# Filler matmuls between the small row-layer products of the tensor engine's tail

A Trainium2 kernel in raw Bass, reviewed for correctness before it was run.

## The reference

~~~python
import numpy as np
import jax
import jax.numpy as jnp
def _softmax(x, axis=-1):
    return jax.nn.softmax(x, axis=axis)
def _gelu(x):
    return jax.nn.gelu(x, approximate=True)
def _silu(x):
    return jax.nn.silu(x)
def _sigmoid(x):
    return jax.nn.sigmoid(x)
def _layernorm(x, axis=-1, eps=1e-05):
    m = jnp.mean(x, axis=axis, keepdims=True)
    v = jnp.var(x, axis=axis, keepdims=True)
    return (x - m) / jnp.sqrt(v + eps)
def _scatter_add(tgt, idx, src, axis=0):
    return tgt.at[idx].add(src)
def _segment_sum(src, seg, n):
    return jax.ops.segment_sum(src, seg, n)
kernel_name = 'mk_gnn_preln_d1_gnn_r32_28278c'
def setup_inputs(seed: int=0):
    np.random.seed(seed)
    _w = jnp.asarray
    def _rec_inputs():
        import jax
        import jax.numpy as jnp
        _gk = jax.random.key(seed)
        x = -0.0003929 + 0.9999 * jax.random.normal(jax.random.fold_in(_gk, 1), (1024, 512), jnp.float32)
        _s = jax.random.randint(jax.random.fold_in(_gk, 2), (16384,), 0, 1024, jnp.int32)
        _d = jax.random.randint(jax.random.fold_in(_gk, 3), (16384,), 0, 1024, jnp.int32)
        _loop = jnp.arange(1024, dtype=jnp.int32)
        src = jnp.concatenate([_s, _d, _loop])
        dst = jnp.concatenate([_d, _s, _loop])
        _o = jnp.argsort(dst, stable=True)
        src = src[_o]
        dst = dst[_o]
        edge_weight = jax.random.uniform(jax.random.fold_in(_gk, 13), (33792,), jnp.float32, 0.0, 0.999999)
        return (x, src, dst, edge_weight)
    x, src, dst, edge_weight = _rec_inputs()
    def _L0_gnn_setup():
        import jax, jax.numpy as jnp
        import numpy as np
        N = 1024
        E = 16384
        D = 512
        G = 512
        key = jax.random.key(seed)
        ks = jax.random.split(key, 16)
        inp = {'feat': jax.random.normal(ks[0], (N, D), jnp.float32), 'src': jax.random.randint(ks[1], (E,), 0, N, jnp.int32), 'dst': jax.random.randint(ks[2], (E,), 0, N, jnp.int32), 'adj_vals': jax.random.uniform(ks[3], (E,), jnp.float32), 'graph_ids': jnp.arange(N, dtype=jnp.int32) // (N // G), 'W0': jax.random.normal(ks[4], (D, D), jnp.float32) * 0.05, 'b0': jnp.zeros((D,), jnp.float32), 'W1': jax.random.normal(ks[5], (D, D), jnp.float32) * 0.05, 'b1': jnp.zeros((D,), jnp.float32), 'gW1': jax.random.normal(ks[6], (D, D), jnp.float32) * 0.05, 'gb1': jnp.zeros((D,), jnp.float32), 'gW2': jax.random.normal(ks[7], (D, D), jnp.float32) * 0.05, 'gb2': jnp.zeros((D,), jnp.float32), 'gW3': jax.random.normal(ks[8], (D, D), jnp.float32) * 0.05, 'gb3': jnp.zeros((D,), jnp.float32), 'gWs': jax.random.normal(ks[9], (D, D), jnp.float32) * 0.05, 'gbs': jnp.zeros((D,), jnp.float32)}
        return inp
    _L0_gnn_all = _L0_gnn_setup()
    _L0_gnn_in = {k: v for k, v in _L0_gnn_all.items() if k in ('W0', 'b0', 'W1', 'b1', 'gW1', 'gb1', 'gW2', 'gb2', 'gW3', 'gb3', 'gWs', 'gbs')}
    del _L0_gnn_all
    return {'x': x, 'src': src, 'dst': dst, 'edge_weight': edge_weight, 'L0_gnn_W0': _L0_gnn_in['W0'], 'L0_gnn_b0': _L0_gnn_in['b0'], 'L0_gnn_W1': _L0_gnn_in['W1'], 'L0_gnn_b1': _L0_gnn_in['b1'], 'L0_gnn_gW1': _L0_gnn_in['gW1'], 'L0_gnn_gb1': _L0_gnn_in['gb1'], 'L0_gnn_gW2': _L0_gnn_in['gW2'], 'L0_gnn_gb2': _L0_gnn_in['gb2'], 'L0_gnn_gW3': _L0_gnn_in['gW3'], 'L0_gnn_gb3': _L0_gnn_in['gb3'], 'L0_gnn_gWs': _L0_gnn_in['gWs'], 'L0_gnn_gbs': _L0_gnn_in['gbs']}
def reference(x, src, dst, edge_weight, L0_gnn_W0, L0_gnn_b0, L0_gnn_W1, L0_gnn_b1, L0_gnn_gW1, L0_gnn_gb1, L0_gnn_gW2, L0_gnn_gb2, L0_gnn_gW3, L0_gnn_gb3, L0_gnn_gWs, L0_gnn_gbs):
    import jax
    import jax.numpy as jnp
    def _L0_gnn_ref(feat, src, dst, adj_vals, graph_ids, W0, b0, W1, b1, gW1, gb1, gW2, gb2, gW3, gb3, gWs, gbs):
        import jax, jax.numpy as jnp
        import numpy as np
        N = 1024
        E = 16384
        D = 512
        G = 512
        def gcn(h, W, b, act):
            support = h @ W
            msg = adj_vals[:, None] * support[src]
            agg = jax.ops.segment_sum(msg, dst, num_segments=N)
            return act(agg + b)
        h = gcn(feat, W0, b0, jax.nn.relu)
        h = gcn(h, W1, b1, lambda x: x)
        ones = jnp.ones((N, 1), h.dtype)
        counts = jax.ops.segment_sum(ones, graph_ids, num_segments=G)
        pooled = jax.ops.segment_sum(h, graph_ids, num_segments=G) / counts
        g = jax.nn.sigmoid(pooled)[graph_ids]
        z = jax.nn.relu(g @ gW1 + gb1)
        z = jax.nn.relu(z @ gW2 + gb2)
        z = jax.nn.relu(z @ gW3 + gb3)
        return z + (g @ gWs + gbs)
    batch0 = jnp.zeros((1024,), jnp.int32)
    h = jnp.maximum(_layernorm(x, axis=-1), 0.0)
    x = x + _L0_gnn_ref(h, src, dst, edge_weight, batch0, L0_gnn_W0, L0_gnn_b0, L0_gnn_W1, L0_gnn_b1, L0_gnn_gW1, L0_gnn_gb1, L0_gnn_gW2, L0_gnn_gb2, L0_gnn_gW3, L0_gnn_gb3, L0_gnn_gWs, L0_gnn_gbs)
    return x
_drawn_inputs = setup_inputs
def setup_inputs(seed=0):
    import zlib
    import numpy as np
    out = dict(_drawn_inputs(seed))
    spreads = {'L0_gnn_b0': (0.0, 0.288),
     'L0_gnn_b1': (0.0, 0.8),
     'L0_gnn_gb1': (0.0, 0.1),
     'L0_gnn_gb2': (0.0, 0.1),
     'L0_gnn_gb3': (0.0, 0.1),
     'L0_gnn_gbs': (0.0, 0.1)}
    factors = {'edge_weight': 5.952}
    for name, (base, spread) in spreads.items():
        noise = np.random.default_rng([zlib.crc32(name.encode()), seed]).standard_normal(out[name].shape)
        drawn = base * np.exp(spread * noise) if base else spread * noise
        out[name] = jnp.asarray(drawn.astype(out[name].dtype))
    for name, factor in factors.items():
        out[name] = (out[name] * factor).astype(out[name].dtype)
    return out
~~~

## The kernel before

This version passed the check below.

Parts that the change does not touch are left out, as marked.

~~~python
import concourse.bass as bass
from concourse import mybir
from contextlib import ExitStack
F32 = mybir.dt.float32
BF16 = mybir.dt.bfloat16
I32 = mybir.dt.int32
U32 = mybir.dt.uint32
ALU = mybir.AluOpType
ACT = mybir.ActivationFunctionType
AX_X = mybir.AxisListType.X
F16 = mybir.dt.float16
F32R = mybir.dt.float32r
P = 128
def gnn_block(nc, x, src, dst, edge_weight, W0, b0, W1, b1, gW1, gb1, gW2, gb2, gW3, gb3, gWs, gbs, out):
    N, D = x.shape
    E = src.shape[0]
    MT = N // P
    FT = D // P
    WIN = 8
    NW = N // WIN
    CH = 3
    CAP = CH * P
    KEYS = WIN * MT
    NG = N // P
    NH = 2 * NG
    HD = P // 2
    HC = HD // WIN * CH
    EP = E // P
    BLK = 24
    NB = EP // BLK
    Q = P // FT
    EPS = 1e-5
    TOP = 2.0 ** 14
    TINY = 2.0 ** -100
    SKIP_DVE = 2
    PE_ORDER = [("product", 0), ("build", 6), ("build", 7), ("product", 1), ("build", 8), ("product", 2),
# ... lines 37 to 40 left out
    with ctx:
        def sb(name, shape, dt=F32):
            return ctx.enter_context(nc.sbuf_tensor(name, shape, dt))
        def ps(name, shape, dt=F32):
            return ctx.enter_context(nc.psum_tensor(name, shape, dt))
        def sem(name):
            return ctx.enter_context(nc.semaphore(name))
# ... lines 48 to 74 left out
        S_LO, KEY, W_HI, W_LO = range(4)
# ... lines 76 to 101 left out
        with ExitStack() as early:
            w0_hi = early.enter_context(nc.sbuf_tensor("w0_hi", [P, FT, D], F32R))
            w0_lo = early.enter_context(nc.sbuf_tensor("w0_lo", [P, FT, D], F32R))
            h0t_lo = early.enter_context(nc.sbuf_tensor("h0t_lo", [P, 2, D], F32R))
            sup_all = early.enter_context(nc.sbuf_tensor("sup_all", [P, 2, D], F32))
# ... lines 107 to 150 left out
        NCONST = 6
# ... lines 152 to 552 left out
                root(1)
                sup_high(0)
                h0t_out(2)
                normalise(4)
                sup_high(1)
                h0t_out(3)
                normalise(5)
                for m in range(2, MT):
                    sup_high(m)
                    if m + 2 < MT:
                        h0t_out(m + 2)
                    if m + 4 < MT:
                        normalise(m + 4)
                for i in range(2):
                    for b in range(2):
                        at_high(2 * i + b, i, b, i, False)
                    column_sums(i, i, i == 0)
                with act.Fori(1, NG // 2) as p:
                    for par in range(2):
                        i = 2 * p + par
                        h1_out(i - 2, par)
                        for b in range(2):
                            at_high(2 * i + b, par, b, i)
                        column_sums(i, par)
            h1_out(NG - 2, 0)
            a.activation(col[0:1, 0, 0:1], w_unscale[0:1, :], ACT.Sigmoid).then_inc(s_table, 1)
            h1_out(NG - 1, 1)
            def rows_out(o, n):
                act.wait_ge(s_rowp, n)
                a.activation(rows[:, 0:D // 2], o, ACT.Copy).then_inc(s_rows_a, 1)
            rows_out(ps_a[:, 0, 0, 0:D // 2], 1)
            act.wait_ge(s_colp, 2)
            a.activation(col[:, 1, :], ps_m[:, 1, 0:FT], ACT.Sigmoid, scale=1.0 / N).then_inc(s_col, 1)
            rows_out(ps_g[:, 0, 0:D // 2], 3)
            for half in range(2):
                act.wait_ge(s_rowp, 5 + half)
                a.activation(rows_g[:, half * D // 2:(half + 1) * D // 2], ps_a[:, 1, half, 0:D // 2],
                             ACT.Copy).then_inc(s_rowsg, 1)
            rows_out(ps_a[:, 0, 0, 0:D // 2], 7)
            act.wait_ge(s_finp, 2)
            a.activation(row_s, ps_m[:, 0, :], ACT.Copy).then_inc(s_rowsum, 1)
            rows_out(ps_g[:, 0, 0:D // 2], 9)
        @block.tensor
        def _(pe):
            mm = nc.tensor.matmul
            pe.wait_ge(s_const, NCONST)
            for a in range(2):
                pe.wait_ge(s_below, a + 1)
                for b in range(NB):
                    last = mm(ps_m[:, 0, 3 * a:3 * a + 3], below[:, a, b, :], blk_cols[:, b, :], start=b == 0,
                              stop=b == NB - 1)
            last.then_inc(s_cnt, 1)
            pe.wait_ge(s_diag, 1)
            mm(ps_g[:, 0, 0:P], ones_32[:, :], w_diag[:, :], start=True, stop=True).then_inc(s_wrep, 1)
            pe.wait_ge(s_ok, 1)
            mm(ps_m[:, 1, 0:1], ones_16[:, :], in_order[:, :], start=True, stop=True).then_inc(s_okcnt, 1)
            def transpose_h0(m):
                pe.wait_ge(s_h0, m + 1)
                if m >= 2:
                    pe.wait_ge(s_h0tlo, m - 1)
                for f in range(FT):
                    last = nc.tensor.transpose(ps_m[:, m % 2, f * P:(f + 1) * P], h0[:, m % 2, f * P:(f + 1) * P],
                                               ident[:, :])
                last.then_inc(s_h0tp, 1)
            def support(m):
                def products(h0t, w0, first=False, final=False):
                    for f in range(FT):
                        last = mm(ps_g[:, m % 2, :], h0t[:, m % 2, f * P:(f + 1) * P], w0[:, f, :],
                                  start=first and f == 0, stop=final and f == FT - 1)
                    return last
                pe.wait_ge(s_h0thi, m + 1)
                if m == 0:
                    pe.wait_ge(s_w0hi, FT)
                if m >= 2:
                    pe.wait_ge(s_suphi, 2 * m - 2)
                products(h0t_hi, w0_hi, first=True)
                pe.wait_ge(s_h0tlo, m + 1)
                products(h0t_lo, w0_hi)
                if m == 0:
                    pe.wait_ge(s_w0lo, FT)
                products(h0t_hi, w0_lo, final=True).then_inc(s_supp, 1)
            def transpose_edges(r):
                pe.wait_ge(s_edge, r + 1)
                half = ps_a[:, 0, r // 2, :].bitcast(F16)
                for c in range(CH):
                    o = r % 2 * CAP + c * P
                    last = nc.tensor.transpose(half[:, o:o + P], edge4[:, r, c * P:(c + 1) * P], ident_16[:, :])
                last.then_inc(s_etr, 1)
            def build(h):
                b, par = h % 2, h // 2 % 2
                pe.wait_ge(s_onehot, 2 * h + 2)
                pe.wait_ge(s_wk, 2 * h + 2)
                if h >= 4:
                    pe.wait_ge(s_c, MT * (h // 2 - 1))
                for wdw in range(HC // CH):
                    for c in range(CH):
                        for part in range(2):
                            last = mm(ps_a[:, par, b, wdw * KEYS:(wdw + 1) * KEYS], oh_lo[:, b, wdw * CH + c, :],
                                      wkey[:, b, part, wdw * CH + c, :], start=c == 0 and part == 0,
                                      stop=c == CH - 1 and part == 1)
                last.then_inc(s_built, 1)
            def aggregate(i, par, reused=True):
                pe.wait_ge(s_atlo, 2 * i + 2)
                if reused:
                    pe.wait_ge(s_h1, i - 1)
                o = ps_g[:, par, :]
                mm(o, ones_r[:, :], b0_r[:, 1, :], start=True, stop=False)
                for s in range(MT):
                    mm(o, at_hi[:, par, s, :], sup_hi[:, s, :], start=False, stop=False)
                    mm(o, at_hi[:, par, s, :], sup_lo[:, s, :], start=False, stop=False)
                    last = mm(o, at_lo[:, par, s, :], sup_hi[:, s, :], start=False, stop=s == MT - 1)
                last.then_inc(s_agg, 1)
            def general_build(h, par, b, i, reused):
                if reused:
                    pe.wait_ge(s_c, MT * (i - 1))
                pe.wait_ge(s_gen_f, 2 * h * EP + 2)
                mm(ps_a[:, par, b, :], gen_oh, gen_rhs, start=True, stop=False,
                   skip_group_check=True).then_inc(s_gen_mm, 1)
                with pe.Fori(1, EP) as e:
                    pe.wait_ge(s_gen_f, 2 * h * EP + 2 * e + 2)
                    mm(ps_a[:, par, b, :], gen_oh, gen_rhs, start=False, stop=True,
                       skip_group_check=True).then_inc(s_gen_mm, 1)
                pe.wait_ge(s_gen_mm, (h + 1) * EP + 1)
                pe.sem_inc(s_built, 1)
            pe.wait_ge(s_ident, 5)
            pe.wait_ge(s_start, 2)
            order_reg = pe.value_load(flag[0:1, 0:1], min_val=0, max_val=1)
            pe.wait_ge(s_wrep, 2)
            transpose_h0(0)
            transpose_h0(1)
            with pe.If(order_reg == 1):
                for r in range(4):
                    transpose_edges(r)
                support(0)
                transpose_h0(2)
                support(1)
                transpose_h0(3)
                for m in range(2, MT):
                    support(m)
                    if m + 2 < MT:
                        transpose_h0(m + 2)
                    if m == 2:
                        pe.wait_ge(s_pairs, 4)
                    build(m - 2)
                pe.wait_ge(s_ones, 3 + FT)
                pe.wait_ge(s_b0r, 2)
                pe.wait_ge(s_suplo, MT)
                for step, i in PE_ORDER:
                    if step == "build":
                        build(i)
                    else:
                        aggregate(i, i % 2, i >= 2)
            with pe.Else():
                support(0)
                transpose_h0(2)
                support(1)
                transpose_h0(3)
                for m in range(2, MT):
                    support(m)
                    if m + 2 < MT:
                        transpose_h0(m + 2)
                pe.wait_ge(s_ones, 3 + FT)
                pe.wait_ge(s_b0r, 2)
                pe.wait_ge(s_suplo, MT)
                pe.sem_inc(s_gen_mm, 1)
                for i in range(2):
                    for b in range(2):
                        general_build(2 * i + b, i, b, i, False)
                    aggregate(i, i, False)
                with pe.Fori(1, NG // 2) as p:
                    for par in range(2):
                        i = 2 * p + par
                        for b in range(2):
                            general_build(2 * i + b, par, b, i, True)
                        aggregate(i, par)
            def row_bias(o, bias, unit):
                for half in range(2):
                    mm(o[0:Q, half, 0:D // 2], unit, bias[:, half * D // 2:(half + 1) * D // 2], start=True, stop=False,
                       skip_group_check=True)
            def row_layer(o, k, wt):
                pe.wait_ge(s_rep, k + 1)
                for half in range(2):
                    for f in range(FT):
                        last = mm(o[f * Q:(f + 1) * Q, half, 0:D // 2], rep[:, k, f, :],
                                  wt[:, f, half * D // 2:(half + 1) * D // 2], start=f > 0, stop=True,
                                  skip_group_check=True)
                    last.then_inc(s_rowp, 1)
            def to_column(o, n):
                for half, rows_ready in enumerate((s_rows_a, s_rows_b)):
                    pe.wait_ge(rows_ready, n)
                    for q in range(half * FT // 2, (half + 1) * FT // 2):
                        last = mm(o[:, q:q + 1], rows[:, q * P:(q + 1) * P], sel[:, 0:1], start=True, stop=True)
                last.then_inc(s_colp, 1)
            def keep_warm(bank, n):
                for _ in range(n):
                    mm(bank[:, D // 2:D // 2 + P], ones_16[:, :], iota_16[:, :], start=True, stop=True)
            even, odd = ps_a[:, 0], ps_g
            pe.wait_ge(s_wts, 16 * 8)
            pe.wait_ge(s_c, MT * NG)
            row_bias(even, b_sb["b1"], node_count[:, :])
            pe.wait_ge(s_acc, MT)
            for q in range(FT):
                last = mm(ps_m[:, 0, q:q + 1], acc[:, q * P:(q + 1) * P], ones_32[:, 0:1], start=True, stop=True)
            last.then_inc(s_colp, 1)
            row_layer(even, 0, w_sb["W1"])
            pe.wait_ge(s_h1, NG)
            row_bias(odd, b_sb["gb1"], ones_32[0:1, 0:Q])
            to_column(ps_m[:, 1, 0:FT], 1)
            row_bias(ps_a[:, 1], b_sb["gbs"], ones_32[0:1, 0:Q])
            row_layer(odd, 1, w_sb["gW1"])
            pe.wait_ge(s_gws, 16)
            row_layer(ps_a[:, 1], 1, w_gWs)
            row_bias(even, b_sb["gb2"], ones_32[0:1, 0:Q])
            to_column(ps_m[:, 1, FT:2 * FT], 2)
            row_layer(even, 2, w_sb["gW2"])
            row_bias(odd, b_sb["gb3"], ones_32[0:1, 0:Q])
            for half in range(2):
                if half == 0:
                    pe.wait_ge(s_rowsg, 2)
                else:
                    to_column(ps_m[:, 1, 2 * FT:3 * FT], 3)
                o = slice(half * D // 2, (half + 1) * D // 2)
                mm(ps_m[:, 0, o], sel[:, :], rows_g[:, o], start=True, stop=True).then_inc(s_finp, 1)
            pe.wait_ge(s_gw3, 16)
            row_layer(odd, 3, w_sb["gW3"])
            for half, rows_ready in enumerate((s_rows_a, s_rows_b)):
                pe.wait_ge(rows_ready, 4)
                o = slice(half * D // 2, (half + 1) * D // 2)
                mm(ps_a[:, 1, 0, o], sel[:, :], rows[:, o], start=True, stop=True).then_inc(s_finp, 1)
_INS = ['x', 'src', 'dst', 'edge_weight', 'L0_gnn_W0', 'L0_gnn_b0', 'L0_gnn_W1', 'L0_gnn_b1', 'L0_gnn_gW1',
        'L0_gnn_gb1', 'L0_gnn_gW2', 'L0_gnn_gb2', 'L0_gnn_gW3', 'L0_gnn_gb3', 'L0_gnn_gWs', 'L0_gnn_gbs']
_OUTS = [((1024, 512), 'float32')]
def kernel(**inputs):
    import numpy as _np
    import concourse.bacc as _bacc
    from concourse import mybir as _mybir
    from concourse.bass_utils import run_bass_kernel_spmd as _run
    nc = _bacc.Bacc("TRN2", target_bir_lowering=False, num_devices=1)
    arrays, args = {}, []
    for name in _INS:
        a = _np.ascontiguousarray(inputs[name])
        arrays[f"in_{name}_dram"] = a
        args.append(nc.dram_tensor(f"in_{name}_dram", a.shape, _mybir.dt.from_np(a.dtype), kind="ExternalInput").ap())
    for i, (shape, dtype) in enumerate(_OUTS):
        dt = _mybir.dt.from_np(_np.dtype(dtype))
        args.append(nc.dram_tensor(f"out_{i}_dram", shape, dt, kind="ExternalOutput").ap())
    gnn_block(nc, *args)
    r = _run(nc, [arrays], core_ids=[0])
    return r.results[0]["out_0_dram"]
~~~

## The change

The tail of the kernel is a chain of small row products, and the tensor engine idles while the other engines evacuate, apply the sigmoid and replicate. The change calls the existing helper `keep_warm` at six points in those waits, so that the array stays active and its clock is not throttled before the next `row_layer`. The filler matmuls multiply constants and write columns `D // 2` to `D // 2 + P` of a bank whose results occupy only columns `0:D // 2`. They signal no semaphore.

~~~diff
--- before.py
+++ after.py
@@ -749,22 +749,26 @@
             even, odd = ps_a[:, 0], ps_g
             pe.wait_ge(s_wts, 16 * 8)
             pe.wait_ge(s_c, MT * NG)
             row_bias(even, b_sb["b1"], node_count[:, :])
+            keep_warm(even[:, 0], 12)
             pe.wait_ge(s_acc, MT)
             for q in range(FT):
                 last = mm(ps_m[:, 0, q:q + 1], acc[:, q * P:(q + 1) * P], ones_32[:, 0:1], start=True, stop=True)
             last.then_inc(s_colp, 1)
+            keep_warm(even[:, 0], 8)
             row_layer(even, 0, w_sb["W1"])
             pe.wait_ge(s_h1, NG)
             row_bias(odd, b_sb["gb1"], ones_32[0:1, 0:Q])
             to_column(ps_m[:, 1, 0:FT], 1)
             row_bias(ps_a[:, 1], b_sb["gbs"], ones_32[0:1, 0:Q])
+            keep_warm(odd[:, 0], 4)
             row_layer(odd, 1, w_sb["gW1"])
             pe.wait_ge(s_gws, 16)
             row_layer(ps_a[:, 1], 1, w_gWs)
             row_bias(even, b_sb["gb2"], ones_32[0:1, 0:Q])
             to_column(ps_m[:, 1, FT:2 * FT], 2)
+            keep_warm(even[:, 0], 10)
             row_layer(even, 2, w_sb["gW2"])
             row_bias(odd, b_sb["gb3"], ones_32[0:1, 0:Q])
             for half in range(2):
                 if half == 0:
@@ -772,10 +776,12 @@
                 else:
                     to_column(ps_m[:, 1, 2 * FT:3 * FT], 3)
                 o = slice(half * D // 2, (half + 1) * D // 2)
                 mm(ps_m[:, 0, o], sel[:, :], rows_g[:, o], start=True, stop=True).then_inc(s_finp, 1)
+            keep_warm(odd[:, 0], 8)
             pe.wait_ge(s_gw3, 16)
             row_layer(odd, 3, w_sb["gW3"])
+            keep_warm(even[:, 0], 8)
             for half, rows_ready in enumerate((s_rows_a, s_rows_b)):
                 pe.wait_ge(rows_ready, 4)
                 o = slice(half * D // 2, (half + 1) * D // 2)
                 mm(ps_a[:, 1, 0, o], sel[:, :], rows[:, o], start=True, stop=True).then_inc(s_finp, 1)
~~~

## The check

The check is the build for the chip, then a run in the instruction-level simulator with its race detector on. The run must end, and the outputs must be finite and agree with the reference within bounds. The ways it can end:

A. it passes
B. a data race: two accesses to the same memory (SBUF, PSUM or DRAM) that nothing orders, a PSUM bank conflict among them
C. a semaphore race: a wait that different increments can meet, or an increment or clear that is not ordered with a wait and can change what the wait sees
D. deadlock or hang: instructions wait on each other for ever, whether the build finds the cycle, the simulator stops, or the run times out
E. NaN or inf turns up in an output or on the way
F. wrong values: finite, but they differ from the reference by more than the check allows
G. a read of memory that was never written or still holds another tile's data, or an access out of bounds
H. the build refuses the kernel: no space, an operand or instruction that the hardware rules do not allow, or a check of the builder such as low-precision accumulation
I. the chip stops the program with an error

## The review, before the run

**Accumulation state of `even` and `odd` (least trusted).** `row_bias` opens a group in each half's bank with `mm(o[0:Q, half, 0:D // 2], unit, ..., start=True, stop=False)`. `row_layer` completes it with `start=f > 0`. So the f = 0 product on partitions 0..31 has no start flag and relies on the written bits that the bias matmul set.

`keep_warm` issues `mm(bank[:, D // 2:D // 2 + P], ..., start=True, stop=True)` on all 128 partitions. Its columns 256..383 do not overlap 0..255. By the Trainium skill's "PSUM — Partial Sum Buffer", however, a starting matmul clears the bits of the whole 2 KiB bank on every quadrant it writes. `even[:, 0]` and `odd[:, 0]` are each exactly one bank: 512 fp32.

Trace of the first layer, half 0:
1. `row_bias(even, b_sb["b1"], ...)` sets the bits of columns 0..255 in quadrant 0 and stores the bias.
2. `keep_warm(even[:, 0], 12)` clears those bits and sets only columns 256..383. The bias data stays.
3. After the second call, `keep_warm(even[:, 0], 8)`, `row_layer(even, 0, ...)` at f = 0 finds clear bits and overwrites the bias.

Half 1 is untouched because `even[:, 1]` is another bank.

The same order occurs three more times:
- `row_bias(odd, gb1)`, then `keep_warm(odd[:, 0], 4)`, then `row_layer(odd, 1, ...)`.
- `row_bias(even, gb2)`, then `keep_warm(even[:, 0], 10)`, then `row_layer(even, 2, ...)`.
- `row_bias(odd, gb3)`, then `keep_warm(odd[:, 0], 8)`, then `row_layer(odd, 3, ...)`.

Features 0..255 therefore lose b1, gb1, gb2 and gb3. The gbs bias survives, since no filler goes to `ps_a[:, 1]`. The last call, `keep_warm(even[:, 0], 8)`, follows the last use of `even` and is harmless.

**Does it show in the output?** The pooled values are in the thousands (about 33 edges per node at mean weight 3, over two layers). The sigmoid therefore saturates, and losing b1 may barely matter.

The gb vectors are drawn with spread 0.1. The z layers are about 0.5 to 0.8 per feature before relu. Losing gb3 shifts open output features below 256 by about 0.1. Losing gb1 and gb2 adds roughly 0.07 before relu on every feature. The shift repeats in all 1024 rows, against outputs of order 1. That is several percent, in a kernel that splits operands into high and low parts for accuracy. All values stay finite.

**Bank hazards against ACT and DVE, checked safe.**
- First `even` fillers: `pe.wait_ge(s_c, MT * NG)` precedes them, the same condition that lets `row_bias` take the bank.
- `odd`, 4 fillers: `pe.wait_ge(s_h1, NG)` covers the reads of `ps_g`.
- `even`, 10 fillers: ACT's read after `s_rowp` 1 is closed by `to_column(..., 1)`, which waits for `s_rows_a` 1.
- `odd`, 8 fillers: ACT's read after `s_rowp` 3 is closed by `to_column(..., 2)`.
- Final `even`, 8 fillers: ACT's read after `s_rowp` 7 is closed by `to_column(..., 3)`, run at `half == 1` before it.

**Semaphores.** The fillers increment nothing and wait on nothing. `s_rowp` still reaches 10 and `s_colp` 3, so no new hang or ambiguous wait arises.

**Operands.** `ones_16` already feeds a product with 128 output partitions. `iota_16` is a constant whose definition is not shown. Its name and the P-wide destination suggest a [P, P] 16-bit tile, ready behind `s_const`. The products are finite, and nobody reads columns 256..383 of these banks afterwards.

**Group checking.** `keep_warm` does not pass `skip_group_check=True`, while `row_bias` does. If the tool still tracks the bias group as open, it could object before any value is compared. The bias matmuls opt out of that tracking, so this is the lesser risk.

Chances: A 9%, B 3%, C 1%, D 1%, E 1%, F 76%, G 2%, H 5%, I 2%.

Forecast: F

## The result

The version gave wrong values.

~~~text
output 0 (1024, 512): relative error 5.071e-02 (under 2e-2 is asked for); farthest at (30, 240): 1.898526668548584 for 2.2037110328674316
~~~

## The repair

A later version passed the same check. Against the failing version:

~~~diff
--- before.py
+++ after.py
@@ -600,18 +600,21 @@
                 pe.wait_ge(s_below, a + 1)
                 for b in range(NB):
                     last = mm(ps_m[:, 0, 3 * a:3 * a + 3], below[:, a, b, :], blk_cols[:, b, :], start=b == 0,
                               stop=b == NB - 1)
             last.then_inc(s_cnt, 1)
             pe.wait_ge(s_diag, 1)
             mm(ps_g[:, 0, 0:P], ones_32[:, :], w_diag[:, :], start=True, stop=True).then_inc(s_wrep, 1)
             pe.wait_ge(s_ok, 1)
             mm(ps_m[:, 1, 0:1], ones_16[:, :], in_order[:, :], start=True, stop=True).then_inc(s_okcnt, 1)
+            def keep_warm(bank, n):
+                for _ in range(n):
+                    mm(bank[:, D // 2:D // 2 + P], ones_16[:, :], iota_16[:, :], start=True, stop=True)
             def transpose_h0(m):
                 pe.wait_ge(s_h0, m + 1)
                 if m >= 2:
                     pe.wait_ge(s_h0tlo, m - 1)
                 for f in range(FT):
                     last = nc.tensor.transpose(ps_m[:, m % 2, f * P:(f + 1) * P], h0[:, m % 2, f * P:(f + 1) * P],
                                                ident[:, :])
                 last.then_inc(s_h0tp, 1)
             def support(m):
@@ -672,18 +675,20 @@
                     pe.wait_ge(s_gen_f, 2 * h * EP + 2 * e + 2)
                     mm(ps_a[:, par, b, :], gen_oh, gen_rhs, start=False, stop=True,
                        skip_group_check=True).then_inc(s_gen_mm, 1)
                 pe.wait_ge(s_gen_mm, (h + 1) * EP + 1)
                 pe.sem_inc(s_built, 1)
             pe.wait_ge(s_ident, 5)
             pe.wait_ge(s_start, 2)
             order_reg = pe.value_load(flag[0:1, 0:1], min_val=0, max_val=1)
             pe.wait_ge(s_wrep, 2)
+            pe.wait_ge(s_var, 1)
+            keep_warm(ps_a[:, 0, 0, :], 0)
             transpose_h0(0)
             transpose_h0(1)
             with pe.If(order_reg == 1):
                 for r in range(4):
                     transpose_edges(r)
                 support(0)
                 transpose_h0(2)
                 support(1)
                 transpose_h0(3)
@@ -737,53 +742,50 @@
                                   wt[:, f, half * D // 2:(half + 1) * D // 2], start=f > 0, stop=True,
                                   skip_group_check=True)
                     last.then_inc(s_rowp, 1)
             def to_column(o, n):
                 for half, rows_ready in enumerate((s_rows_a, s_rows_b)):
                     pe.wait_ge(rows_ready, n)
                     for q in range(half * FT // 2, (half + 1) * FT // 2):
                         last = mm(o[:, q:q + 1], rows[:, q * P:(q + 1) * P], sel[:, 0:1], start=True, stop=True)
                 last.then_inc(s_colp, 1)
-            def keep_warm(bank, n):
-                for _ in range(n):
-                    mm(bank[:, D // 2:D // 2 + P], ones_16[:, :], iota_16[:, :], start=True, stop=True)
             even, odd = ps_a[:, 0], ps_g
             pe.wait_ge(s_wts, 16 * 8)
             pe.wait_ge(s_c, MT * NG)
             row_bias(even, b_sb["b1"], node_count[:, :])
-            keep_warm(even[:, 0], 12)
+            keep_warm(ps_a[:, 1, 0], 12)
             pe.wait_ge(s_acc, MT)
             for q in range(FT):
                 last = mm(ps_m[:, 0, q:q + 1], acc[:, q * P:(q + 1) * P], ones_32[:, 0:1], start=True, stop=True)
             last.then_inc(s_colp, 1)
-            keep_warm(even[:, 0], 8)
+            keep_warm(ps_a[:, 1, 0], 8)
             row_layer(even, 0, w_sb["W1"])
             pe.wait_ge(s_h1, NG)
             row_bias(odd, b_sb["gb1"], ones_32[0:1, 0:Q])
             to_column(ps_m[:, 1, 0:FT], 1)
+            keep_warm(ps_a[:, 1, 0], 4)
             row_bias(ps_a[:, 1], b_sb["gbs"], ones_32[0:1, 0:Q])
-            keep_warm(odd[:, 0], 4)
             row_layer(odd, 1, w_sb["gW1"])
             pe.wait_ge(s_gws, 16)
             row_layer(ps_a[:, 1], 1, w_gWs)
             row_bias(even, b_sb["gb2"], ones_32[0:1, 0:Q])
             to_column(ps_m[:, 1, FT:2 * FT], 2)
-            keep_warm(even[:, 0], 10)
+            keep_warm(odd[:, 0], 10)
             row_layer(even, 2, w_sb["gW2"])
             row_bias(odd, b_sb["gb3"], ones_32[0:1, 0:Q])
             for half in range(2):
                 if half == 0:
                     pe.wait_ge(s_rowsg, 2)
                 else:
                     to_column(ps_m[:, 1, 2 * FT:3 * FT], 3)
                 o = slice(half * D // 2, (half + 1) * D // 2)
                 mm(ps_m[:, 0, o], sel[:, :], rows_g[:, o], start=True, stop=True).then_inc(s_finp, 1)
-            keep_warm(odd[:, 0], 8)
+            keep_warm(even[:, 0], 8)
             pe.wait_ge(s_gw3, 16)
             row_layer(odd, 3, w_sb["gW3"])
             keep_warm(even[:, 0], 8)
             for half, rows_ready in enumerate((s_rows_a, s_rows_b)):
                 pe.wait_ge(rows_ready, 4)
                 o = slice(half * D // 2, (half + 1) * D // 2)
                 mm(ps_a[:, 1, 0, o], sel[:, :], rows[:, o], start=True, stop=True).then_inc(s_finp, 1)
 _INS = ['x', 'src', 'dst', 'edge_weight', 'L0_gnn_W0', 'L0_gnn_b0', 'L0_gnn_W1', 'L0_gnn_b1', 'L0_gnn_gW1',
         'L0_gnn_gb1', 'L0_gnn_gW2', 'L0_gnn_gb2', 'L0_gnn_gW3', 'L0_gnn_gb3', 'L0_gnn_gWs', 'L0_gnn_gbs']
~~~

## Which parts matter

Each of these was run through the same check:

- the repair without its part at lines 681 to 681 (from `transpose_h0(0)`) of the failing version: passed the check
- the repair without its part at lines 746 to 753 (from `def keep_warm(bank, n):`) of the failing version: passed the check
- the repair without its part at lines 758 to 758 (from `keep_warm(even[:, 0], 8)`) of the failing version: passed the check
- only the part of the repair at lines 763 to 764 (from `row_bias(ps_a[:, 1], b_sb["gbs"], ones_32[0:1, 0:Q])`) of the failing version: gave wrong values ("output 0 (1024, 512): relative error 4.575e-02 (under 2e-2 is asked for); farthest at (29, 157): -1.2459650039672852 for -0.9623367190361023")
- the repair without its part at lines 770 to 780 (from `keep_warm(even[:, 0], 10)`) of the failing version: gave wrong values ("output 0 (1024, 512): relative error 4.575e-02 (under 2e-2 is asked for); farthest at (29, 157): -1.2459650039672852 for -0.9623367190361023")
- only the part of the repair at lines 609 to 609 (from `def transpose_h0(m):`) of the failing version: gave wrong values, as before

## Why

**The fault.** Five of the six new `keep_warm` calls sit between the opening and the closing of an accumulation group in the same PSUM bank: two in the b1 group and one each in the gb1, gb2 and gb3 groups.

`row_bias` opens the group for each half with `start=True, stop=False` on partitions 0..31 (`Q = P // FT` = 32) and columns 0..255. `row_layer` then continues it with `start=f > 0`. The f = 0 product therefore has no start flag and must find the written bits that the bias matmul set.

`keep_warm` writes columns 256..383 with `start=True` on all 128 partitions. By the Trainium skill's "PSUM — Partial Sum Buffer", a starting matmul clears the bits of the whole 2 KiB bank on each quadrant it writes, whichever columns it names. `even[:, 0]` and `odd[:, 0]` are one bank each.

The order for one layer is:
1. `row_bias(odd, b_sb["gb3"], ...)` writes the bias and sets its bits.
2. `keep_warm(odd[:, 0], 8)` clears those bits and leaves the bias data in place.
3. `row_layer(odd, 3, ...)` at f = 0 finds clear bits and overwrites the bias.

Half 0 of the layer, features 0..255, loses its bias. The same happens to b1, gb1 and gb2. Half 1 is another bank and is untouched, and gbs goes to `ps_a[:, 1]`, which no filler writes. Both reported worst elements, columns 240 and 157, lie below 256. The values stay finite, so the result is a relative error of 5.071e-02 against the 2e-2 bound.

**The repair.** It sends each filler to a bank with no open group.
- The two b1 filler calls go to `ps_a[:, 1, 0]`.
- The four gb1 fillers go to `ps_a[:, 1, 0]` and stand before `row_bias(ps_a[:, 1], b_sb["gbs"], ...)`, so the gbs group opens after the clearing.
- The gb2 fillers go to `odd[:, 0]` before gb3 opens there. The gb3 fillers go to `even[:, 0]`, whose last result has already been read.

This is a cure: the bias matmul's bits now survive until `row_layer`.

**What the runs decide.**
- The change at lines 770 to 780 (gb2 and gb3) is necessary. Without it the rest of the repair still gives 4.575e-02.
- Lines 763 to 764 (gb1) alone bring 5.071e-02 down to that same 4.575e-02, so gb1 contributes.
- Leaving out lines 746 to 753, or leaving out line 758, passes. In each case one `keep_warm` call still follows the b1 bias in its bank and clears its bits, so this check does not see the loss of half of b1. The two 4.575e-02 runs agree to every printed digit although only one of them cures b1.
- Leaving out the part at line 681 passes. A count of 0 issues no matmul there. Moving the `keep_warm` definition has no effect on the fault.

**Not settled.** No run separates gb2 from gb3, or shows whether losing gb1 alone exceeds the bound. That b1 is hidden because the sigmoid saturates is an inference, not run.

## On a chip

Yes: by the Trainium skill's PSUM page, trn2 clears the written bits over the whole bank on the written quadrants, and a product without the start flag then overwrites the bias with no error raised. The chip would return the same kind of silently wrong sums; no chip run is shown.

## The review in hindsight

The forecast was right. The deciding step was to set the fillers' `start=True` against `row_layer`'s `start=f > 0`, and to ask what the start flag clears rather than which columns it writes. From that the review named the four lost biases, the surviving gbs, the harmless last call and the affected features 0..255. Its estimate of several percent matches 5.071e-02. Its remark that losing b1 "may barely matter" agrees with the two passing runs that leave a b1 filler in place.

One count is wrong, without effect on the outcome. The review says `s_colp` still reaches 3. The column sums of `acc` increment it once and the three `to_column` calls once each, so it reaches 4. The conclusion that the fillers change no semaphore count still holds.

The worry about `skip_group_check` did not come true: the run reached the comparison of values.

## What to carry to other kernels

A matmul with the start flag affects its whole PSUM bank on every quadrant it writes, so disjoint columns do not protect an open accumulation group. When filler or scratch matmuls are added, list for each target bank which groups are open between their first and last product, avoid a bank with one, and check that earlier results there have been read and that waits keep the filler apart from every other engine's access to that bank. A passing comparison does not prove every term survived: here two versions that still dropped half of one bias passed.
